# Multi-head attention on gathered embeddings, then quantized linear layer with residual

A Trainium2 kernel in raw Bass, and a series of changes to it. Each change is traced through the code, then its result is given.

The attention block covers 16 batches of four head groups, each step split into 16 units, and lists its dense products in tables (`PROLOGUE`, `FIRST`, `MID`, `LAST`, `EPILOGUE`) by group and slot. The tensor engine runs dense products, two score passes and the value product; the scalar engine takes the high half of many dense results and the exponentials, the vector engine the low halves, row maxima and layer norms, and GPSIMD the embedding gathers and sums of `probs`. The tensor, scalar and vector engines walk the same tables in the same order, and counted semaphores such as `dense_full`, `hi_ready`, `dense_done`, `ln1` and `s1_full` order them. `probs` also serves as staging for the output weights and the rotary tables before the batches start. A second block rescales the stored rows and the weight `wf`, rounds both to a coarse grid, multiplies them and adds a residual.

## The inputs

The reference program's inputs, by name, type and shape:

~~~text
x: int32 [16, 512]
L0_tok_weight: float32 [8000, 64]
L0_attn_Wq: float32 [512, 512]
L0_attn_bq: float32 [512]
L0_attn_Wk: float32 [512, 512]
L0_attn_bk: float32 [512]
L0_attn_Wv: float32 [512, 512]
L0_attn_bv: float32 [512]
L0_attn_Wo: float32 [512, 512]
L0_attn_bo: float32 [512]
L0_attn_spiral_weight: float32 [16]
L0_attn_helix_rotation: float32 [512]
L0_ffn_weight: float32 [512, 512]
L0_ffn_bias: float32 [512]
~~~

## The kernel

This version passes the check below. Parts that the changes do not touch are left out, as marked.

~~~python
from contextlib import ExitStack
import concourse.bass as bass
from concourse import mybir
ALU = mybir.AluOpType
ACT = mybir.ActivationFunctionType
AX_X = mybir.AxisListType.X
F32 = mybir.dt.float32
F32R = mybir.dt.float32r
BF16 = mybir.dt.bfloat16
I32 = mybir.dt.int32
U32 = mybir.dt.uint32
P = 128
B = 16
S = 512
E_DIM = 64
HEADS = 16
DH = S // HEADS
GH = 4
GROUPS = HEADS // GH
NT = S // P
STEPS = B * GROUPS
UNITS = GH * NT
DENSE_BANKS = 3
S2_BANKS = 2
AHEAD = 5
QK_ROWS = 3 * DH
QKM_ROWS = QK_ROWS + 2
EPS = 1e-5
FP8_RANGE = 448.0 * 0.8
MAGIC = 1.5 * 2.0 ** 23
DEN = 8
MID = [(0, 0, "v0"), (0, 1, "pq"), (0, 3, "pk"), (0, 4, "v1"), (0, 6, "v2"), (0, DEN, "den"), (0, 10, "v3"),
       (0, 12, "wo0"), (0, 13, "mt"), (0, 15, "wo1"),
       (1, 1, "pq"), (1, 2, "wo2"), (1, 4, "pk"), (1, 5, "wo3"), (1, 6, "mean"), (1, 7, "tu"), (1, DEN, "den"),
       (1, 9, "aq"), (1, 10, "h0_0"), (1, 11, "h0_1"), (1, 12, "mt"), (1, 12, "h0_2"), (1, 13, "h0_3"), (1, 15, "ak"),
       (2, 1, "tr"), (2, 3, "pq"), (2, 5, "pk"), (2, DEN, "den"), (2, 12, "mt"),
       (3, 1, "pq"), (3, 3, "pk"), (3, DEN, "den"), (3, 10, "av"), (3, 12, "mt")]
CENTER_AT = ((0, 14), (1, 1), (1, 4), (1, 7))
PREPARE = ("mean", "tu", "h0_0", "h0_1", "h0_2", "h0_3", "aq", "tr", "ak", "av")
WO = ("wo0", "wo1", "wo2", "wo3")
FIRST = [x for x in MID if x[2] not in WO and x[::2] != (0, "den")]
LAST = [x for x in MID if x[2] not in PREPARE and not (x[0] >= 2 and x[2] in ("pq", "pk")) and x[::2] != (3, "mt")]
PROLOGUE = [(0, 0, n) for n in ("mean", "tu", "h0_0", "h0_1", "h0_2", "h0_3", "aq", "tr", "ak")] + [
    (0, 0, "pq"), (0, 0, "pk"), (1, 0, "pq"), (1, 0, "pk"), (0, 0, "av"), (0, 0, "mt")]
EPILOGUE = [(0, 0, "den")] + [(0, 0, n) for n in WO]
ITEMS = {"prologue": PROLOGUE, "first": FIRST, "mid": MID, "last": LAST, "epilogue": EPILOGUE}
HI = ("pq", "pk", "mt", "tu", "tr", "aq", "ak", "av")
def bank_of(part, g, name):
    return [x[::2] for x in ITEMS[part]].index((g, name)) % DENSE_BANKS
def count(part, b, g, name, counts):
    def size(p, upto=None):
        return sum(1 for gg, _, n in ITEMS[p][:upto] if counts(p, gg, n))
# ... lines 53 to 62 left out
def number(part, b, g, name):
    return count(part, b, g, name, lambda *x: True)
def hi_number(part, b, g, name):
    return count(part, b, g, name, lambda p, gg, n: n in HI)
def bank_number(part, b, g, name):
    bank = bank_of(part, g, name)
    return count(part, b, g, name, lambda p, gg, n: bank_of(p, gg, n) == bank)
def s2_bank(i):
    return 1 if i == UNITS - 1 and UNITS % S2_BANKS == 1 else i % S2_BANKS
def s2_back(i):
    return next(n for n in range(1, UNITS + 1) if s2_bank((i - n) % UNITS) == s2_bank(i))
def items_at(part, g, slot):
    return [n for gg, ss, n in ITEMS[part] if gg == g and ss == slot]
def for_batches(eng, body):
# ... lines 77 to 82 left out
def stand_alone(eng, sem):
    eng.sem_inc(sem, 1)
def attention_block(nc, d, xc_dram, stats):
    with ExitStack() as ctx:
        def sb(name, shape, dt=F32):
            return ctx.enter_context(nc.sbuf_tensor(name, shape, dt))
        def pb(name, shape):
            return ctx.enter_context(nc.psum_tensor(name, shape, F32))
        def sem(name):
            return ctx.enter_context(nc.semaphore(name))
# ... lines 93 to 167 left out
        def wait_done(eng, part, b, g, name):
            eng.wait_ge(dense_done[bank_of(part, g, name)], bank_number(part, b, g, name))
        wo_stage = probs[:, 0, :, :]
        L = S + GROUPS
        flat = probs[:, 1:4, :, :].rearrange("p a h n -> p (a h n)")
        def region(i):
            return flat[:, i * L:(i + 1) * L]
        rot, spiral, cosr, sinr, turn, red = (region(i) for i in range(6))
        bias_in = region(6)
        ROT_LOADS = 4
        LOADS = 7
        @block.sync
        def _(sp):
# ... lines 181 to 210 left out
            def max_rows(part, b, g, slot):
                sp.wait_ge(hi_ready, hi_number(part, b, g, "mt"))
                sp.dma_start(q_stack[slot][QK_ROWS:QK_ROWS + 1, :, :].bitcast(F32), m_parts[0:GH, :].bitcast(F32)).then_inc(m_loaded, 16)
                wait_done(sp, part, b, g, "mt")
                sp.dma_start(q_stack[slot][QK_ROWS + 1:QKM_ROWS, :, :].bitcast(F32), m_parts[DH:DH + GH, :].bitcast(F32)).then_inc(m_loaded, 16)
            def store_xc(pb_, st):
                sp.wait_ge(xc_ready, NT * pb_ + st + 1)
# ... lines 218 to 223 left out
            def batch(part, b, parity):
                for g in range(GROUPS):
                    has = [n for gg, _, n in ITEMS[part] if gg == g]
                    if g == 0 and part != "last":
                        load_ids(b + 1)
                    if g == 1 and part != "first":
                        store_xc(b - 1, 1)
                    if "pq" in has:
                        stack_q(part, b, g, 4 * b + g + 2, (g + 2) % GROUPS)
                    if "pk" in has:
                        stack_k(part, b, g, 4 * b + g + 2, (g + 2) % GROUPS)
                    if g == 1 and part != "first":
                        for st in range(2, NT):
                            store_xc(b - 1, st)
                    if "mt" in has:
                        max_rows(part, b, g, (g + 1) % GROUPS)
                    if g == 0 and part != "first":
                        store_xc(b - 1, 0)
# ... lines 242 to 247 left out
        def _(pe):
# ... lines 249 to 272 left out
            def make_a(ps_d, n):
                for jt in range(NT):
                    last = pe.matmul(ps_d[:, :], cent2[:, jt, :, :].rearrange("p c e -> p (c e)"), w_in[n][:, jt, :],
                                     start=(jt == 0), stop=(jt == NT - 1))
                last.then_inc(dense_full, 1)
            def project(ps_d, n, nb, g):
                pe.wait_ge(xtop_ready, nb + 1)
                pe.matmul(ps_d[:, :], a_hi[n][:, g * P:(g + 1) * P], x_stk[:, :], start=True, stop=False)
                pe.matmul(ps_d[:, :], a_lo[n][:, g * P:(g + 1) * P], x_stk[:, :], start=False, stop=True).then_inc(dense_full, 1)
# ... lines 282 to 306 left out
            def scores_st(k, g, u, first):
                if u == 0:
                    pe.wait_ge(stack_loaded, 96 * (k + 1))
                if not (first and u < 2):
                    pe.wait_ge(max_done, UNITS * k + u - 1)
                j, st = u // NT, u % NT
                pe.matmul(ps_s1[:, u % 2, :], q_stack[g][0:QK_ROWS, j, st * P:(st + 1) * P], k_stack[g][0:QK_ROWS, j, :],
                          start=True, stop=True).then_inc(s1_full, 1)
# ... lines 315 to 334 left out
            def dense(part, b, parity, g, name):
                ps_d = open_dense(part, b, g, name)
                nb, npar = (0, 0) if part == "prologue" else (b + 1, 1 - parity)
                if name == "mean":
                    mean(ps_d, nb)
                elif name == "tu":
                    turn_e(ps_d, nb, False)
                elif name == "tr":
                    turn_e(ps_d, nb, True)
                elif name.startswith("h0_"):
                    h0_rows(ps_d, nb, npar, int(name[3]))
                elif name in ("aq", "ak", "av"):
                    if name == "aq":
                        wait_done(pe, part, b, 0 if part == "prologue" else 1, "mean")
                    make_a(ps_d, name[1])
                elif name in ("pq", "pk"):
                    if (part, g) == ("prologue", 0) or (part != "prologue" and g == 2):
                        wait_done(pe, part, b, 0 if part == "prologue" else 1, "a" + name[1])
                        wait_done(pe, part, b, 0 if part == "prologue" else 2, "tr")
                    if part == "prologue":
                        project(ps_d, name[1], 0, g)
                    else:
                        project(ps_d, name[1], b + (g + 2) // GROUPS, (g + 2) % GROUPS)
                elif name[0] == "v":
                    project_v(ps_d, int(name[1]))
                elif name == "mt":
                    if part == "prologue" or (part != "last" and g == GROUPS - 1):
                        wait_done(pe, part, b, 0 if part == "prologue" else 3, "av")
                    turn_max(ps_d, 0 if part == "prologue" else GROUPS * b + g + 1, 0 if part == "prologue" else (g + 1) % GROUPS)
                elif name == "den":
                    denominators(ps_d, STEPS - 1 if part == "epilogue" else GROUPS * b + g - 1)
                else:
                    out_proj(ps_d, B - 1 if part == "epilogue" else b - 1, 1 if part == "epilogue" else 1 - parity, int(name[2]))
            pe.wait_ge(consts, 2)
            pe.wait_ge(pool_const, 2)
            for g, _, name in PROLOGUE:
                if name == "aq":
                    pe.wait_ge(w_ready, 2)
                if name == "mt":
                    for u in range(UNITS):
                        scores_st(0, 0, u, True)
                dense("prologue", 0, 0, g, name)
            pe.wait_ge(wo_ready, 2)
            pe.wait_ge(pool_const, 2 + GROUPS)
            for u in range(AHEAD):
                scores_st(1, 1, u, False)
            def batch(part, b, parity):
                for g in range(GROUPS):
                    k = GROUPS * b + g
                    for i in range(UNITS):
                        for name in items_at(part, g, i):
                            dense(part, b, parity, g, name)
                        u = i + AHEAD
                        if u < UNITS and not (part == "last" and g + 1 >= GROUPS):
                            scores_st(k + 1, (g + 1) % GROUPS, u, False)
                        if u >= UNITS and not (part == "last" and g + 2 >= GROUPS):
                            scores_st(k + 2, (g + 2) % GROUPS, u - UNITS, False)
                        scores_ts(k, g, i, part == "first" and g == 0)
                        if i == 1 and not (part == "first" and g == 0):
                            times_v(k - 1, g - 1 if g else GROUPS - 1, NT - 1, False, part, b)
                        if i in (5, 9, 13):
                            times_v(k, g, (i - 5) // 4, part == "first" and g == 0, part, b)
            for_batches(pe, batch)
            times_v(STEPS - 1, GROUPS - 1, NT - 1, False)
            for g, _, name in EPILOGUE:
                dense("epilogue", B - 1, 1, g, name)
        @block.scalar
        def _(act):
            act.wait_ge(trig, 1)
            act.activation(cosr, cosr, ACT.Sin).then_inc(trig_act, 1)
            act.wait_ge(trig, 2)
            act.activation(sinr, sinr, ACT.Sin).then_inc(trig_act, 1)
            act.preload_act_table_set("natural_log_exp_and_others")
            def hi(part, b, g, name, out, bias=None):
                act.wait_ge(dense_full, number(part, b, g, name))
                src = ps_dense[bank_of(part, g, name)][0:out.shape[0], :]
                if bias is None:
                    act.copy(out, src).then_inc(hi_ready, 1)
                else:
                    act.activation(out, src, ACT.Identity, bias=bias).then_inc(hi_ready, 1)
            def dense(part, b, parity, g, name):
                nb, npar = (0, 0) if part == "prologue" else (b + 1, 1 - parity)
                if name in ("pq", "pk"):
                    gg = g if part == "prologue" else (g + 2) % GROUPS
                    kk = g if part == "prologue" else GROUPS * b + g + 2
                    if not (part == "prologue" and g == 0):
                        act.wait_ge(stack_loaded, 96 * kk)
                    out, bias = (q_hi, bq) if name == "pq" else (k_hi, bk)
                    hi(part, b, g, name, out[:, :], bias[:, gg:gg + 1])
                elif name == "tu":
                    hi(part, b, g, name, e_hi[npar][:, :])
                elif name == "tr":
                    if part != "prologue":
                        act.wait_ge(xtop_ready, nb)
                    hi(part, b, g, name, x_hi[:, :])
                elif name in ("aq", "ak", "av"):
                    hi(part, b, g, name, a_hi[name[1]][:, :])
                elif name == "mt":
                    if part != "prologue":
                        act.wait_ge(m_loaded, 32 * (GROUPS * b + g + 1))
                    hi(part, b, g, name, m_parts[0:GH, :])
                elif name[0] == "v":
                    tt = int(name[1])
                    if part != "first":
                        act.wait_ge(pv_done, NT * GROUPS * b - NT + tt + 1)
                    act.wait_ge(dense_full, number(part, b, g, name))
                    bank = bank_of(part, g, name)
                    act.copy(v_sb[:, tt, :], ps_dense[bank][:, :]).then_inc(dense_done[bank], 1)
                elif name == "den":
                    inverse_den(part, b, g)
            def inverse_den(part, b, g):
                k = STEPS - 1 if part == "epilogue" else GROUPS * b + g - 1
                if not (isinstance(k, int) and k == 0):
                    act.wait_ge(olo_done, k)
                act.wait_ge(dense_full, number(part, b, g, "den"))
                bank = bank_of(part, g, "den")
                act.activation(o_sb[:, :], ps_dense[bank][:, :], ACT.Ln).then_inc(dense_done[bank], 1)
                wait_done(act, part, b, g, "den")
                act.activation(o_sb[:, :], o_sb[:, :], ACT.Exp, scale=-1.0).then_inc(rden, 1)
            def rsqrt(nb):
                act.wait_ge(ln1, 10 * nb + 5)
                act.activation(ln1v[:, :], ve1[:, :], ACT.Ln).then_inc(rsq, 1)
                act.wait_ge(rsq, 2 * nb + 1)
                act.activation(y1[:, :], ln1v[:, :], ACT.Exp, scale=-0.5).then_inc(rsq, 1)
            def copy_raw(k, first):
                act.wait_ge(pv_done, NT * (k + 1))
                if not first:
                    act.wait_ge(o_scaled, k)
                act.copy(o_raw[:, :], ps_o[:, :]).then_inc(raw_copied, 1)
            def o_hi_part(part, b, g, k, gk):
                act.wait_ge(o_scaled, k + 1)
                if g == 1 and part in ("mid", "last"):
                    act.wait_ge(dense_full, number(part, b, 1, "wo3"))
                act.activation(o_hi[:, gk, :], o_sb[:, :], ACT.Identity, bias=bv[:, gk:gk + 1]).then_inc(ohi_done, 1)
            def center(pb_, st):
                act.wait_ge(ln2, 17 * pb_ + 4 * st + 3)
                act.wait_ge(xc_stored[st % 2], 16 + 16 * (NT // 2 * pb_ + st // 2))
                act.activation(xc[:, st % 2, :], h1[:, st % 2, :], ACT.Identity, bias=negm[:, st:st + 1]).then_inc(xc_ready, 1)
            def exp_unit(k, i, first):
                tt, j = i // GH, i % GH
                act.wait_ge(s2_full, UNITS * k + i + 1)
                if j == 0 and tt < NT - 1 and not first:
                    act.wait_ge(added, 3 * (k - 1) + tt + 1)
                act.activation(probs[:, tt, j, :], ps_s2[:, s2_bank(i), :], ACT.Exp).then_inc(exp_done, 1)
            for g, _, name in PROLOGUE:
                if name == "aq":
                    act.wait_ge(wo_loaded, 16)
                    act.copy(wo_hi[:, :, :], wo_stage).then_inc(wo_ready, 1)
                dense("prologue", 0, 0, g, name)
                if name == "h0_3":
                    rsqrt(0)
            def batch(part, b, parity):
                for g in range(GROUPS):
                    k = GROUPS * b + g
                    start = part == "first" and g == 0
                    for i in range(UNITS):
                        for name in items_at(part, g, i):
                            dense(part, b, parity, g, name)
                        if i == 3 and not start:
                            copy_raw(k - 1, part == "first" and g == 1)
                        if i == DEN + 2 and not start:
                            o_hi_part(part, b, g, k - 1, g - 1 if g else GROUPS - 1)
                        if g == 1 and i == 14 and part != "last":
                            rsqrt(b + 1)
                        if part != "first":
                            for st, at in enumerate(CENTER_AT):
                                if at == (g, i):
                                    center(b - 1, st)
                        exp_unit(k, i, start)
            act.wait_ge(w_ready, 2)
            act.wait_ge(wo_ready, 2)
            for_batches(act, batch)
            copy_raw(STEPS - 1, False)
# ... lines 508 to 512 left out
        def _(dve):
            dve.memset(ones_mean[:, :], 1.0 / S).then_inc(consts, 1)
            dve.memset(ones_den[:, :], 1.0).then_inc(consts, 1)
            dve.wait_ge(rot_loaded, 16 * ROT_LOADS)
            two_pi = 6.283185307179586
# ... lines 518 to 521 left out
            def link(ins):
                chain[0] += 1
                ins.then_inc(trig_dve, 1)
                dve.wait_ge(trig_dve, chain[0])
# ... lines 526 to 536 left out
            link(dve.scalar_tensor_tensor(red, cosr, float(DH) ** -0.5, spiral, ALU.mult, ALU.mult))
            def scale_weights():
                dve.wait_ge(trig_act, 2)
                dve.wait_ge(loaded, 16 * LOADS)
                for n, scale, bias, at in (("q", red, bq, 0), ("k", sinr, bk, GROUPS)):
                    dve.tensor_tensor(bias[:, :], bias_in[:, at:at + GROUPS], scale[:, S:L], ALU.mult)
                    dve.tensor_tensor(w_in[n][:, :, :], w_in[n][:, :, :],
                                      scale[:, 0:S].unsqueeze(1).to_broadcast([P, NT, S]), ALU.mult).then_inc(w_ready, 1)
            def lo(part, b, g, name, out, hi_tile, bias=None, rows=slice(0, P)):
                dve.wait_ge(hi_ready, hi_number(part, b, g, name))
                bank = bank_of(part, g, name)
                src = ps_dense[bank][rows, :]
                if bias is None:
                    dve.tensor_tensor(out, src, hi_tile.bitcast(F32), ALU.subtract).then_inc(dense_done[bank], 1)
                else:
                    dve.scalar_tensor_tensor(out, src, bias, hi_tile.bitcast(F32), ALU.add, ALU.subtract).then_inc(dense_done[bank], 1)
            def dense(part, b, parity, g, name):
                nb, npar = (0, 0) if part == "prologue" else (b + 1, 1 - parity)
                bank = bank_of(part, g, name)
                ps_d = ps_dense[bank]
                if name in ("pq", "pk"):
                    gg = g if part == "prologue" else (g + 2) % GROUPS
                    hi_t, lo_t, bias = (q_hi, q_lo, bq) if name == "pq" else (k_hi, k_lo, bk)
                    lo(part, b, g, name, lo_t[:, :], hi_t[:, :], bias[:, gg:gg + 1])
                elif name == "tu":
                    lo(part, b, g, name, e_lo[npar][:, :], e_hi[npar][:, :])
                elif name == "tr":
                    lo(part, b, g, name, x_stk[E_DIM:P, :], x_hi[E_DIM:P, :], rows=slice(E_DIM, P))
                elif name in ("aq", "ak", "av"):
                    lo(part, b, g, name, a_lo[name[1]][:, :], a_hi[name[1]][:, :])
                elif name == "mt":
                    lo(part, b, g, name, m_parts[DH:DH + GH, :], m_parts[0:GH, :], rows=slice(0, GH))
                elif name == "mean":
                    dve.wait_ge(dense_full, number(part, b, g, name))
                    dve.tensor_tensor(cent2[:, :, :, :], emb[:, :, :].unsqueeze(2).to_broadcast([P, NT, 2, E_DIM]),
                                      ps_d[:, 0:E_DIM].unsqueeze(1).unsqueeze(1).to_broadcast([P, NT, 2, E_DIM]),
                                      ALU.subtract).then_inc(dense_done[bank], 1)
                elif name.startswith("h0_"):
                    st = int(name[3])
                    dve.wait_ge(dense_full, number(part, b, g, name))
                    dve.bn_stats(bn1[:, st, :], ps_d[:, :]).then_inc(dense_done[bank], 1)
                    if st == NT - 1:
                        variance(part, b, g, nb)
                elif name in WO:
                    h1_rows(ps_d, bank, part, b, g, int(name[2]))
            def variance(part, b, g, nb):
                wait_done(dve, part, b, g, "h0_3")
                stand_alone(dve, dve_waited)
                for st in range(NT):
                    dve.bn_aggr(mv1[:, st, :], bn1[:, st, :]).then_inc(ln1, 1)
                dve.wait_ge(ln1, 10 * nb + 4)
                dve.tensor_scalar(ve1[:, :], mv1[:, :, 1], EPS, None, ALU.add).then_inc(ln1, 1)
            def newton(nb):
                dve.wait_ge(rsq, 2 * (nb + 1))
                dve.tensor_tensor(t1[:, :], y1[:, :], y1[:, :], ALU.mult).then_inc(ln1, 1)
                dve.wait_ge(ln1, 10 * nb + 6)
                dve.tensor_tensor(ln1v[:, :], t1[:, :], ve1[:, :], ALU.mult).then_inc(ln1, 1)
                dve.wait_ge(ln1, 10 * nb + 7)
                dve.tensor_scalar(t1[:, :], ln1v[:, :], -0.5, 1.5, ALU.mult, ALU.add).then_inc(ln1, 1)
                dve.wait_ge(ln1, 10 * nb + 8)
                dve.scalar_tensor_tensor(r8[:, :], y1[:, :], 0.125, t1[:, :], ALU.mult, ALU.mult).then_inc(ln1, 1)
                dve.wait_ge(ln1, 10 * nb + 9)
                dve.tensor_tensor(emb2[:, :, :, :], emb[:, :, :].unsqueeze(2).to_broadcast([P, NT, 2, E_DIM]),
                                  r8[:, :].unsqueeze(2).unsqueeze(2).to_broadcast([P, NT, 2, E_DIM]),
                                  ALU.mult).then_inc(ln1, 1)
            def row_max(k, g, u):
                dve.wait_ge(s1_full, UNITS * k + u + 1)
                j, st = u // NT, u % NT
                dve.tensor_reduce(negmax[:, g % 2, st, j:j + 1], ps_s1[:, u % 2, :], AX_X, ALU.max, negate=True).then_inc(max_done, 1)
            def scale_o(k):
                dve.wait_ge(rden, k + 1)
                dve.wait_ge(raw_copied, k + 1)
                dve.tensor_tensor(o_sb[:, :], o_raw[:, :], o_sb[:, :], ALU.mult).then_inc(o_scaled, 1)
            def o_lo_part(k, gk):
                dve.wait_ge(ohi_done, k + 1)
                dve.scalar_tensor_tensor(o_lo[:, gk, :], o_sb[:, :], bv[:, gk:gk + 1], o_hi[:, gk, :].bitcast(F32),
                                         ALU.add, ALU.subtract).then_inc(olo_done, 1)
            def h1_rows(ps_d, bank, part, b, g, st):
                pb_ = B - 1 if part == "epilogue" else b - 1
                if st:
                    centered_max(pb_, st - 1)
                dve.wait_ge(dense_full, number(part, b, g, f"wo{st}"))
                dve.tensor_tensor(h1[:, st % 2, :], ps_d[:, :], bo[:, :], ALU.add).then_inc(dense_done[bank], 1)
                wait_done(dve, part, b, g, f"wo{st}")
                dve.bn_stats(bn2[:, :], h1[:, st % 2, :]).then_inc(ln2, 1)
                dve.wait_ge(ln2, 17 * pb_ + 4 * st + 1)
                stand_alone(dve, dve_waited)
                dve.bn_aggr(mv2[:, st, 0:2], bn2[:, :]).then_inc(ln2, 1)
                dve.wait_ge(ln2, 17 * pb_ + 4 * st + 2)
                dve.tensor_scalar(negm[:, st:st + 1], mv2[:, st, 0:1], -1.0, None, ALU.mult).then_inc(ln2, 1)
            def centered_max(pb_, st):
                dve.wait_ge(xc_ready, NT * pb_ + st + 1)
                dve.tensor_reduce(mv2[:, st, 2:3], xc[:, st % 2, :], AX_X, ALU.max, apply_absolute_value=True).then_inc(ln2, 1)
            def keep_stats(pb_):
                dve.wait_ge(ln2, 17 * pb_ + 16)
                dve.tensor_copy(stats[:, bass.ds(12 * pb_, 12)], mv2[:, :, :].rearrange("p t c -> p (t c)")).then_inc(ln2, 1)
            for g, _, name in PROLOGUE:
                if name == "h0_0":
                    scale_weights()
                if name == "av":
                    dve.wait_ge(wo_loaded, 16)
                    dve.wait_ge(wo_ready, 1)
                    dve.tensor_tensor(wo_lo[:, :, :], wo_stage, wo_hi[:, :, :].bitcast(F32), ALU.subtract).then_inc(wo_ready, 1)
                if name == "tr":
                    newton(0)
                if name == "mt":
                    for u in range(UNITS):
                        row_max(0, 0, u)
                dense("prologue", 0, 0, g, name)
            for u in range(AHEAD):
                row_max(1, 1, u)
            def batch(part, b, parity):
                for g in range(GROUPS):
                    k = GROUPS * b + g
                    start = part == "first" and g == 0
                    for i in range(UNITS):
                        u = i + AHEAD
                        if u < UNITS and not (part == "last" and g + 1 >= GROUPS):
                            row_max(k + 1, (g + 1) % GROUPS, u)
                        if u >= UNITS and not (part == "last" and g + 2 >= GROUPS):
                            row_max(k + 2, (g + 2) % GROUPS, u - UNITS)
                        for name in items_at(part, g, i):
                            dense(part, b, parity, g, name)
                        if i == DEN + 1 and not start:
                            scale_o(k - 1)
                        if i == DEN + 3 and not start:
                            o_lo_part(k - 1, g - 1 if g else GROUPS - 1)
                        if g == 1 and i == 15 and part != "last":
                            newton(b + 1)
                        if g == 1 and i == 8 and part != "first":
                            centered_max(b - 1, NT - 1)
                            keep_stats(b - 1)
            for_batches(dve, batch)
            scale_o(STEPS - 1)
            o_lo_part(STEPS - 1, GROUPS - 1)
            for st in range(NT):
                dense("epilogue", B - 1, 1, 0, f"wo{st}")
            centered_max(B - 1, NT - 1)
            keep_stats(B - 1)
        @block.gpsimd
        def _(pool):
            pool.memset(ident[:, :], 0.0).then_inc(pool_const, 1)
            pool.wait_ge(pool_const, 1)
            pool.affine_select(out=ident[:, :], in_=ident[:, :], compare_op=ALU.not_equal, fill=1.0, base=0,
                               pattern=[[-1, P]], channel_multiplier=1).then_inc(pool_const, 1)
            def gather(nb, first):
                pool.wait_ge(ids_loaded, 16 * (nb + 1))
                if not first:
                    pool.wait_ge(ln1, 10 * nb)
                    pool.wait_ge(emb2_ready, nb)
                    stand_alone(pool, pool_waited)
                for tt in range(NT):
                    pool.indirect_dma_start(emb[:, tt, :], None, d["table"],
                                            bass.IndirectOffsetOnAxis(ap=ids[:, tt:tt + 1].bitcast(U32), axis=0)).then_inc(gathered, 16)
            def double(part, b, nb, first):
                pool.wait_ge(gathered, 16 * NT * (nb + 1))
                if not first:
                    if part == "first":
                        pool.wait_ge(dense_full, number("prologue", 0, 0, "tr"))
                    else:
                        pool.wait_ge(dense_full, number("mid", b - 1, 2, "tr"))
                stand_alone(pool, pool_waited)
                pool.tensor_scalar(emb2[:, :, :, :], emb[:, :, :].unsqueeze(2).to_broadcast([P, NT, 2, E_DIM]),
                                   1.0, 0.0, ALU.mult, ALU.add).then_inc(emb2_ready, 1)
            def stack_e(part, b, g, nb, par):
                pool.wait_ge(hi_ready, hi_number(part, b, g, "tu"))
                stand_alone(pool, pool_waited)
                pool.tensor_scalar(e_stk8[par][0:E_DIM, :], e_hi[par][0:E_DIM, :].bitcast(F32), 0.125, 0.0,
                                   ALU.mult, ALU.add).then_inc(stk8_ready, 1)
                wait_done(pool, part, b, g, "tu")
                pool.wait_ge(stk8_ready, 2 * nb + 1)
                if part != "prologue":
                    pool.wait_ge(added, 3 * (GROUPS * b + 1))
                stand_alone(pool, pool_waited)
                pool.tensor_scalar(e_stk8[par][E_DIM:P, :], e_lo[par][E_DIM:P, :].bitcast(F32), 0.125, 0.0,
                                   ALU.mult, ALU.add).then_inc(stk8_ready, 1)
                pool.wait_ge(stk8_ready, 2 * (nb + 1))
            def stack_x(part, b, g, nb):
                pool.wait_ge(hi_ready, hi_number(part, b, g, "tr"))
                stand_alone(pool, pool_waited)
                pool.tensor_scalar(x_stk[0:E_DIM, :], x_hi[0:E_DIM, :].bitcast(F32), 1.0, 0.0,
                                   ALU.mult, ALU.add).then_inc(xtop_ready, 1)
            def add(k, a):
                pool.wait_ge(pv_done, NT * k + a + 2)
                if a:
                    pool.wait_ge(added, 3 * k + a)
                pool.tensor_tensor(probs[:, a + 1, :, :], probs[:, a, :, :], probs[:, a + 1, :, :], ALU.add).then_inc(added, 1)
            gather(0, True)
            pool.wait_ge(pool_const, 2)
            for slot in range(GROUPS):
                pool.memset(k_stack[slot][QK_ROWS:QKM_ROWS, :, :].bitcast(F32), 1.0).then_inc(pool_const, 1)
            pool.wait_ge(pool_const, 2 + GROUPS)
            double("prologue", 0, 0, True)
            stack_e("prologue", 0, 0, 0, 0)
            stack_x("prologue", 0, 0, 0)
            def batch(part, b, parity):
                for g in range(GROUPS):
                    k = GROUPS * b + g
                    if g == 2 and part != "last":
                        stack_x(part, b, g, b + 1)
                    if not (part == "first" and g == 0):
                        add(k - 1, 2)
                    if g == 1 and part != "last":
                        double(part, b, b + 1, False)
                    if g == 1 and part != "last":
                        stack_e(part, b, g, b + 1, 1 - parity)
                    add(k, 0)
                    add(k, 1)
                    if g == 0 and part != "last":
                        gather(b + 1, False)
            for_batches(pool, batch)
            add(STEPS - 1, 2)
def linear_block(nc, d, xc_dram, stats, out):
    with ExitStack() as ctx:
        def sb(name, shape, dt=F32):
            return ctx.enter_context(nc.sbuf_tensor("lin_" + name, shape, dt))
        def pb(name, shape, dt=F32):
            return ctx.enter_context(nc.psum_tensor("lin_" + name, shape, dt))
        def sem(name):
            return ctx.enter_context(nc.semaphore("lin_" + name))
        TILES = B * NT
        BUFS = 4
# ... lines 759 to 808 left out
        def half(t, h):
            return t[:, h * NT // 2:(h + 1) * NT // 2, :]
        def stages(it, m, mid):
            return [(it - n if mid or 0 <= it - n < B else None) for n in range(3)]
        block = ctx.enter_context(nc.Block())
        @block.sync
        def _(sp):
            sp.dma_start(wf[:, :, :], d["wf"].rearrange("(t p) n -> p t n", p=P)).then_inc(w_loaded, 16)
            sp.dma_start(fb[:, :], d["fb_row"].partition_broadcast(P).rearrange("p a n -> p (a n)")).then_inc(fb_loaded, 16)
            def load(b, i, n):
                sp.dma_start(x[i][:, :, :], xc_dram[b].rearrange("t p n -> p t n")).then_inc(x_loaded[i], 16)
# ... lines 820 to 834 left out
        def _(act):
            act.wait_ge(f_dve, 1)
            act.activation(row["f_ln"][:, :], row["f_ve"][:, :], ACT.Ln).then_inc(f_act, 1)
            act.wait_ge(f_act, 1)
            act.activation(row["f_y"][:, :], row["f_ln"][:, :], ACT.Exp, scale=-0.5).then_inc(f_act, 1)
            act.wait_ge(scales_ready, 1)
            for t in range(NT):
                last = act.activation(wf_y[:, t, :], wf[:, t, :], ACT.Identity, scale=sc[:, 3:4])
            last.then_inc(f_act, 1)
            def body(it, m, mid=False):
                a, bb, _ = stages(it, m, mid)
# ... lines 846 to 853 left out
                if bb is not None:
                    for st in range(NT):
                        act.wait_ge(turned, NT * bb + st + 1)
                        if st == 0 and (mid or bb >= 2):
                            act.wait_ge(f_full, NT * (bb - 1))
                        act.copy(qt[(m + 1) % 2][:, st, :], ps_t[:, st, 0:S]).then_inc(qt_ready, 1)
                if a is not None:
                    act.wait_ge(y_ready, NT * (it + 1))
# ... lines 862 to 864 left out
            def x_count(it, m):
                return (it - m % BUFS) * (16 // BUFS) + 16
            iterations(act, body)
        @block.vector
        def _(dve):
            steps = [0]
            def link(ins):
                steps[0] += 1
                ins.then_inc(f_dve, 1)
                dve.wait_ge(f_dve, steps[0])
# ... lines 875 to 878 left out
            for i in range(3):
                link(dve.memset(sel3[i * DH:i * DH + 1, :], 1.0))
            dve.wait_ge(f_act, 2)
            link(dve.tensor_tensor(row["f_t"][:, :], row["f_y"][:, :], row["f_y"][:, :], ALU.mult))
            link(dve.tensor_tensor(row["f_t2"][:, :], row["f_t"][:, :], row["f_ve"][:, :], ALU.mult))
            link(dve.tensor_scalar(row["f_t"][:, :], row["f_t2"][:, :], -0.5, 1.5, ALU.mult, ALU.add))
            link(dve.tensor_tensor(row["f_r"][:, :], row["f_y"][:, :], row["f_t"][:, :], ALU.mult))
            link(dve.tensor_tensor(row["f_t"][:, :], row["f_r"][:, :], st3[:, :, 2], ALU.mult))
            link(dve.tensor_reduce(am[:, 0:1], row["f_t"][:, :], AX_X, ALU.max))
            dve.wait_ge(w_loaded, 16)
            link(dve.tensor_reduce(am[:, 1:2], wf[:, :, :].rearrange("p t n -> p (t n)"), AX_X, ALU.max, apply_absolute_value=True))
            dve.tensor_copy(amr[:, :], am[:, :]).then_inc(set_up, 1)
            dve.wait_ge(f_pool, 3)
            link(dve.tensor_scalar(sc[:, 0:1], amr[:, 0:1], 1.0 / FP8_RANGE, None, ALU.mult))
            link(dve.tensor_tensor(sc[:, 6:7], amr[:, 0:1], amr[:, 1:2], ALU.max))
            link(dve.tensor_scalar(sc[:, 1:2], sc[:, 6:7], 1.0 / FP8_RANGE, None, ALU.mult))
            dve.reciprocal(sc[:, 2:4], sc[:, 0:2]).then_inc(scales_ready, 1)
            link(dve.tensor_tensor(sc[:, 4:5], sc[:, 0:1], sc[:, 1:2], ALU.mult))
            link(dve.reciprocal(sc[:, 5:6], sc[:, 4:5]))
            link(dve.tensor_scalar(a_mean[:, :, 0, :], row["f_r"][:, :].rearrange("p (b t) -> p b t", t=NT), sc[:, 2:3], None, ALU.mult))
            link(dve.tensor_copy(a_mean[:, :, 1, :], st3[:, :, 0].rearrange("p (b t) -> p b t", t=NT)))
            def mask(out, src):
                return dve.tensor_scalar(out.bitcast(U32), src.bitcast(U32), 0x7F800000, None, ALU.bitwise_and)
            def shifter(out, src):
                return dve.tensor_scalar(out, src, 2.0 ** -6, 1.5 * 2.0 ** 20, ALU.max, ALU.mult)
            dve.wait_ge(fb_loaded, 16)
            link(dve.tensor_scalar(fb_r[:, :], fb[:, :], sc[:, 5:6], None, ALU.mult))
            link(dve.tensor_copy(fb_h[:, :], fb_r[:, :]))
            link(dve.tensor_copy(fb3[0:DH, :], fb_r[0:DH, :]))
            link(dve.tensor_tensor(fb[:, :], fb_r[:, :], fb_h[:, :], ALU.subtract))
            dve.wait_ge(f_act, 3)
            link(mask(wf_c[:, :, :], wf_y[:, :, :]))
            link(shifter(wf_c[:, :, :], wf_c[:, :, :]))
            link(dve.tensor_tensor(wf_y[:, :, :], wf_y[:, :, :], wf_c[:, :, :], ALU.add))
            link(dve.tensor_tensor(wf_q[:, :, :], wf_y[:, :, :], wf_c[:, :, :], ALU.subtract))
            link(dve.tensor_copy(fb3[DH:2 * DH, :], fb[DH:2 * DH, :]))
            link(dve.tensor_copy(fb_h[:, :], fb[:, :]))
            link(dve.tensor_tensor(fb_r[:, :], fb[:, :], fb_h[:, :], ALU.subtract))
            dve.tensor_copy(fb3[2 * DH:3 * DH, :], fb_r[2 * DH:3 * DH, :]).then_inc(wq_done, 1)
            def body(it, m, mid=False):
                a, bb, cc = stages(it, m, mid)
                if a is not None:
                    dve.tensor_copy(cur[:, m % BUFS, :, :].rearrange("p c t -> p (c t)"),
                                    a_mean[:, :, :, :].rearrange("p b c t -> p (b c t)")[:, bass.ds(2 * NT * it, 2 * NT)]).then_inc(cur_ready, 1)
                if bb is not None:
                    for h in range(2):
                        dve.wait_ge(rounded, 2 * bb + h + 1)
                        if h == 0 and (mid or bb >= 2):
                            dve.wait_ge(turned, NT * (bb - 1))
                        dve.tensor_tensor(half(q[(m + 1) % 2], h), half(y[(m + 1) % 2], h), half(c[(m + 1) % 2], h),
                                          ALU.subtract).then_inc(q_ready, 1)
                if a is not None:
                    for h in range(2):
                        dve.wait_ge(y_ready, NT * it + NT // 2 * (h + 1))
                        if h == 0 and (mid or it >= 2):
                            dve.wait_ge(q_ready, 2 * (it - 1))
                        mask(half(c[m % 2], h), half(y[m % 2], h)).then_inc(masked, 1)
                    for h in range(2):
                        dve.wait_ge(masked, 2 * it + h + 1)
                        shifter(half(c[m % 2], h), half(c[m % 2], h)).then_inc(c_ready, 1)
                if cc is not None:
                    for st in range(NT):
# ... lines 941 to 945 left out
                        dve.scalar_tensor_tensor(o[m % 2][:, st, :], ps_f[:, st, :], sc[:, 4:5], x[(m - 2) % BUFS][:, st, :],
                                                 ALU.mult, ALU.add).then_inc(o_ready, 1)
            iterations(dve, body)
        @block.gpsimd
        def _(pool):
# ... lines 951 to 956 left out
            def body(it, m, mid=False):
                a, _, _ = stages(it, m, mid)
                if a is not None:
                    for h in range(2):
                        pool.wait_ge(c_ready, 2 * it + h + 1)
                        pool.tensor_tensor(half(y[m % 2], h), half(y[m % 2], h), half(c[m % 2], h), ALU.add).then_inc(rounded, 1)
            iterations(pool, body)
        @block.tensor
# ... lines 965 to 989 left out
def tower(nc, d, out):
    with ExitStack() as ctx:
        stats = ctx.enter_context(nc.sbuf_tensor("stats", [P, B * NT * 3], F32))
        xc_dram = nc.dram_tensor("xc_dram", (B, NT, P, S), F32, kind="Internal").ap()
        attention_block(nc, d, xc_dram, stats)
        linear_block(nc, d, xc_dram, stats, out)
def kernel(**inputs):
# ... lines 997 to 1001 left out
    def by_dim(v):
        return v.reshape((GROUPS, GH, DH) + v.shape[1:]).swapaxes(1, 2).reshape(v.shape)
    def cols(v):
        return v.reshape(GROUPS, P).T
# ... lines 1006 to 1017 left out
    d = {n[3:]: nc.dram_tensor(n, v.shape, mybir.dt.from_np(v.dtype), kind="ExternalInput").ap() for n, v in arrays.items()}
    out = nc.dram_tensor("out", (B, S, S), F32, kind="ExternalOutput").ap()
# ... lines 1020 to 1023 left out
~~~

## The check

Each version is built for the chip and then run in the instruction-level simulator with its race detector on. The run must end, and the outputs must be finite and agree with the reference within bounds. A version can fail by a data race (a PSUM bank conflict among them), a semaphore race, a deadlock, NaN or inf, wrong values, a read of memory that it has not written, or a refusal by the build. The simulator fills memory that was never written with NaN and refuses most reads of bytes that still belong to an earlier tile.

## Change 1, to the kernel above

This one passes the check and is taken as given; a later change starts from it.

~~~diff
--- before.py
+++ after.py
@@ -32,8 +32,8 @@
 MID = [(0, 0, "v0"), (0, 1, "pq"), (0, 3, "pk"), (0, 4, "v1"), (0, 6, "v2"), (0, DEN, "den"), (0, 10, "v3"),
        (0, 12, "wo0"), (0, 13, "mt"), (0, 15, "wo1"),
        (1, 1, "pq"), (1, 2, "wo2"), (1, 4, "pk"), (1, 5, "wo3"), (1, 6, "mean"), (1, 7, "tu"), (1, DEN, "den"),
-       (1, 9, "aq"), (1, 10, "h0_0"), (1, 11, "h0_1"), (1, 12, "mt"), (1, 12, "h0_2"), (1, 13, "h0_3"), (1, 15, "ak"),
-       (2, 1, "tr"), (2, 3, "pq"), (2, 5, "pk"), (2, DEN, "den"), (2, 12, "mt"),
+       (1, 9, "h0_0"), (1, 10, "h0_1"), (1, 11, "h0_2"), (1, 12, "mt"), (1, 13, "h0_3"), (1, 14, "aq"),
+       (2, 0, "tr"), (2, 1, "ak"), (2, 3, "pq"), (2, 5, "pk"), (2, DEN, "den"), (2, 12, "mt"),
        (3, 1, "pq"), (3, 3, "pk"), (3, DEN, "den"), (3, 10, "av"), (3, 12, "mt")]
 CENTER_AT = ((0, 14), (1, 1), (1, 4), (1, 7))
 PREPARE = ("mean", "tu", "h0_0", "h0_1", "h0_2", "h0_3", "aq", "tr", "ak", "av")
@@ -349,7 +349,7 @@
                     make_a(ps_d, name[1])
                 elif name in ("pq", "pk"):
                     if (part, g) == ("prologue", 0) or (part != "prologue" and g == 2):
-                        wait_done(pe, part, b, 0 if part == "prologue" else 1, "a" + name[1])
+                        wait_done(pe, part, b, 0 if part == "prologue" else {"pq": 1, "pk": 2}[name], "a" + name[1])
                         wait_done(pe, part, b, 0 if part == "prologue" else 2, "tr")
                     if part == "prologue":
                         project(ps_d, name[1], 0, g)
@@ -375,7 +375,6 @@
                         scores_st(0, 0, u, True)
                 dense("prologue", 0, 0, g, name)
             pe.wait_ge(wo_ready, 2)
-            pe.wait_ge(pool_const, 2 + GROUPS)
             for u in range(AHEAD):
                 scores_st(1, 1, u, False)
             def batch(part, b, parity):
@@ -405,6 +404,8 @@
             act.wait_ge(trig, 2)
             act.activation(sinr, sinr, ACT.Sin).then_inc(trig_act, 1)
             act.preload_act_table_set("natural_log_exp_and_others")
+            act.wait_ge(wo_loaded, 16)
+            act.copy(wo_hi[:, :, :], wo_stage).then_inc(wo_ready, 1)
             def hi(part, b, g, name, out, bias=None):
                 act.wait_ge(dense_full, number(part, b, g, name))
                 src = ps_dense[bank_of(part, g, name)][0:out.shape[0], :]
@@ -477,9 +478,6 @@
                     act.wait_ge(added, 3 * (k - 1) + tt + 1)
                 act.activation(probs[:, tt, j, :], ps_s2[:, s2_bank(i), :], ACT.Exp).then_inc(exp_done, 1)
             for g, _, name in PROLOGUE:
-                if name == "aq":
-                    act.wait_ge(wo_loaded, 16)
-                    act.copy(wo_hi[:, :, :], wo_stage).then_inc(wo_ready, 1)
                 dense("prologue", 0, 0, g, name)
                 if name == "h0_3":
                     rsqrt(0)
@@ -633,6 +631,10 @@
             for g, _, name in PROLOGUE:
                 if name == "h0_0":
                     scale_weights()
+                if name == "tu":
+                    for slot in range(GROUPS):
+                        last = dve.memset(k_stack[slot][QK_ROWS:QKM_ROWS, :, :].bitcast(F32), 1.0)
+                    last.then_inc(consts, 1)
                 if name == "av":
                     dve.wait_ge(wo_loaded, 16)
                     dve.wait_ge(wo_ready, 1)
@@ -722,10 +724,6 @@
                     pool.wait_ge(added, 3 * k + a)
                 pool.tensor_tensor(probs[:, a + 1, :, :], probs[:, a, :, :], probs[:, a + 1, :, :], ALU.add).then_inc(added, 1)
             gather(0, True)
-            pool.wait_ge(pool_const, 2)
-            for slot in range(GROUPS):
-                pool.memset(k_stack[slot][QK_ROWS:QKM_ROWS, :, :].bitcast(F32), 1.0).then_inc(pool_const, 1)
-            pool.wait_ge(pool_const, 2 + GROUPS)
             double("prologue", 0, 0, True)
             stack_e("prologue", 0, 0, 0, 0)
             stack_x("prologue", 0, 0, 0)
~~~

## Change 2, on top of change 1

~~~diff
--- before.py
+++ after.py
@@ -375,6 +375,7 @@
                         scores_st(0, 0, u, True)
                 dense("prologue", 0, 0, g, name)
             pe.wait_ge(wo_ready, 2)
+            pe.wait_ge(consts, 3)
             for u in range(AHEAD):
                 scores_st(1, 1, u, False)
             def batch(part, b, parity):
@@ -404,8 +405,6 @@
             act.wait_ge(trig, 2)
             act.activation(sinr, sinr, ACT.Sin).then_inc(trig_act, 1)
             act.preload_act_table_set("natural_log_exp_and_others")
-            act.wait_ge(wo_loaded, 16)
-            act.copy(wo_hi[:, :, :], wo_stage).then_inc(wo_ready, 1)
             def hi(part, b, g, name, out, bias=None):
                 act.wait_ge(dense_full, number(part, b, g, name))
                 src = ps_dense[bank_of(part, g, name)][0:out.shape[0], :]
@@ -478,6 +477,9 @@
                     act.wait_ge(added, 3 * (k - 1) + tt + 1)
                 act.activation(probs[:, tt, j, :], ps_s2[:, s2_bank(i), :], ACT.Exp).then_inc(exp_done, 1)
             for g, _, name in PROLOGUE:
+                if name == "aq":
+                    act.wait_ge(wo_loaded, 16)
+                    act.copy(wo_hi[:, :, :], wo_stage).then_inc(wo_ready, 1)
                 dense("prologue", 0, 0, g, name)
                 if name == "h0_3":
                     rsqrt(0)
~~~

The change adds a tensor-engine wait for `consts` to reach 3 after the prologue and returns the scalar copy into `wo_hi` to just before `aq`. Two things are to be checked: whether the third `consts` increment covers all four `k_stack` memsets before any matmul reads those rows, and whether `wo_hi` is written before `wo_lo` is computed and before `probs` overwrites `wo_stage`.

`consts` gets two increments from the `ones_mean` and `ones_den` memsets. At "tu" four `k_stack` memsets follow, with `last.then_inc(consts, 1)` on the fourth. The Trainium skill's PSUM page states that the VectorE queue is a strict FIFO, and its VectorE page gives a memset one cycle per element. With `GH` × `S` = 2048 elements per partition, the third memset's tail lands well before the fourth completes. Prologue `scores_st` reads rows `0:QK_ROWS`, 0 to 95; `scores_ts` is called only in `batch`, behind `pe.wait_ge(consts, 3)`. The count of 3 covers all four slots.

The scalar engine waits for `wo_loaded`, copies `wo_stage` and brings `wo_ready` to 1. "aq" is the seventh entry of `PROLOGUE`; before it `rsqrt(0)` needs `ln1` at 5, from the sixth. The vector engine subtracts at "av", the fourteenth, behind `dve.wait_ge(wo_ready, 1)`, giving 2. The first `exp_unit` overwrites `probs[:, 0, 0, :]` only behind `act.wait_ge(wo_ready, 2)`, when both reads of `wo_stage` are over.

Verdict: it passes the check.

Result: the version passed the check.

## Change 3, to the kernel above

~~~diff
--- before.py
+++ after.py
@@ -892,7 +892,7 @@
             link(dve.tensor_scalar(sc[:, 0:1], amr[:, 0:1], 1.0 / FP8_RANGE, None, ALU.mult))
             link(dve.tensor_tensor(sc[:, 6:7], amr[:, 0:1], amr[:, 1:2], ALU.max))
             link(dve.tensor_scalar(sc[:, 1:2], sc[:, 6:7], 1.0 / FP8_RANGE, None, ALU.mult))
-            dve.reciprocal(sc[:, 2:4], sc[:, 0:2]).then_inc(scales_ready, 1)
+            link(dve.reciprocal(sc[:, 2:4], sc[:, 0:2]))
             link(dve.tensor_tensor(sc[:, 4:5], sc[:, 0:1], sc[:, 1:2], ALU.mult))
             link(dve.reciprocal(sc[:, 5:6], sc[:, 4:5]))
             link(dve.tensor_scalar(a_mean[:, :, 0, :], row["f_r"][:, :].rearrange("p (b t) -> p b t", t=NT), sc[:, 2:3], None, ALU.mult))
@@ -901,16 +901,16 @@
                 return dve.tensor_scalar(out.bitcast(U32), src.bitcast(U32), 0x7F800000, None, ALU.bitwise_and)
             def shifter(out, src):
                 return dve.tensor_scalar(out, src, 2.0 ** -6, 1.5 * 2.0 ** 20, ALU.max, ALU.mult)
+            link(dve.tensor_scalar(wf_y[:, :, :], wf[:, :, :], sc[:, 3:4], None, ALU.mult))
+            link(mask(wf_c[:, :, :], wf_y[:, :, :]))
+            link(shifter(wf_c[:, :, :], wf_c[:, :, :]))
+            link(dve.tensor_tensor(wf_y[:, :, :], wf_y[:, :, :], wf_c[:, :, :], ALU.add))
+            link(dve.tensor_tensor(wf_q[:, :, :], wf_y[:, :, :], wf_c[:, :, :], ALU.subtract))
             dve.wait_ge(fb_loaded, 16)
             link(dve.tensor_scalar(fb_r[:, :], fb[:, :], sc[:, 5:6], None, ALU.mult))
             link(dve.tensor_copy(fb_h[:, :], fb_r[:, :]))
             link(dve.tensor_copy(fb3[0:DH, :], fb_r[0:DH, :]))
             link(dve.tensor_tensor(fb[:, :], fb_r[:, :], fb_h[:, :], ALU.subtract))
-            dve.wait_ge(f_act, 3)
-            link(mask(wf_c[:, :, :], wf_y[:, :, :]))
-            link(shifter(wf_c[:, :, :], wf_c[:, :, :]))
-            link(dve.tensor_tensor(wf_y[:, :, :], wf_y[:, :, :], wf_c[:, :, :], ALU.add))
-            link(dve.tensor_tensor(wf_q[:, :, :], wf_y[:, :, :], wf_c[:, :, :], ALU.subtract))
             link(dve.tensor_copy(fb3[DH:2 * DH, :], fb[DH:2 * DH, :]))
             link(dve.tensor_copy(fb_h[:, :], fb[:, :]))
             link(dve.tensor_tensor(fb_r[:, :], fb[:, :], fb_h[:, :], ALU.subtract))
~~~

The change computes the scaled `wf_y` on the vector engine, moves the `wf_q` rounding ahead of the `fb` work, and makes the `sc[:, 2:4]` reciprocal increment `f_dve` instead of `scales_ready`. Two things are to be checked: whether every write of `wf_y` is ordered against the rounding steps that use it, and whether every remaining wait on `scales_ready` can be met.

On the vector engine `wf_y` is now written by a `tensor_scalar` from `wf`, read by `mask`, rewritten by the add and read by the subtraction into `wf_q`. Each step goes through `link`, which waits on `f_dve` before the next, so these are ordered among themselves. The scalar engine keeps its four `act.activation(wf_y[:, t, :], wf[:, t, :], ACT.Identity, scale=sc[:, 3:4])` writes, while the diff drops `dve.wait_ge(f_act, 3)`. The rounding no longer waits for those writes, which is a fault, but they stand behind `act.wait_ge(scales_ready, 1)`.

That wait was fed by `dve.reciprocal(sc[:, 2:4], sc[:, 0:2]).then_inc(scales_ready, 1)`. Inside `link` the same reciprocal gets `ins.then_inc(f_dve, 1)`, so `scales_ready` stays at 0 against 1. The vector engine passes its own `f_dve` wait and goes on.

The scalar queue stands at the wait for good, with `iterations(act, body)` behind it. No `qt` copy runs, `qt_ready` stays at 0, and the stray `wf_y` writes are never reached. The block cannot end: it deadlocks.

Verdict: it deadlocks.

Result: the version deadlocked.

~~~text
DeadlockException: Deadlock detected!
simulate(): machine quiescent with 64 timeline(s) still parked — deadlock:
  core 0 I-7078: parked on SemWait { wait: SyncWait { sync_type: semaphore, id: 164, ant_name: Some("lin_o_ready"), wait_mode: sem_ge_imm, wait_value: Some(4), wait_reg: None }, receive_overhead_ns: 0 }
  core 0 I-7189: parked on SemWait { wait: SyncWait { sync_type: semaphore, id: 153, ant_name: Some("lin_scales_ready"), wait_mode: sem_ge_imm, wait_value: Some(1), wait_reg: None }, receive_overhead_ns: 8 }
  core 0 I-7190: parked on DeviceAcquire { device: Engine { engine: Activation, component: WAIT_STAGE }, role: OTHER, parts: DeviceParts { mask: 65535, mode: 0 } }
  core 0 I-7191: parked on DeviceAcquire { device: Engine { engine: Activation, component: WAIT_STAGE }, role: OTHER, parts: DeviceParts { mask: 65535, mode: 0 } }
[cut]
~~~

## Change 4, to the kernel above

~~~diff
--- before.py
+++ after.py
@@ -32,8 +32,8 @@
 MID = [(0, 0, "v0"), (0, 1, "pq"), (0, 3, "pk"), (0, 4, "v1"), (0, 6, "v2"), (0, DEN, "den"), (0, 10, "v3"),
        (0, 12, "wo0"), (0, 13, "mt"), (0, 15, "wo1"),
        (1, 1, "pq"), (1, 2, "wo2"), (1, 4, "pk"), (1, 5, "wo3"), (1, 6, "mean"), (1, 7, "tu"), (1, DEN, "den"),
-       (1, 9, "aq"), (1, 10, "h0_0"), (1, 11, "h0_1"), (1, 12, "mt"), (1, 12, "h0_2"), (1, 13, "h0_3"), (1, 15, "ak"),
-       (2, 1, "tr"), (2, 3, "pq"), (2, 5, "pk"), (2, DEN, "den"), (2, 12, "mt"),
+       (1, 9, "h0_0"), (1, 10, "h0_1"), (1, 11, "h0_2"), (1, 12, "mt"), (1, 13, "h0_3"), (1, 14, "aq"),
+       (2, 0, "tr"), (2, 1, "ak"), (2, 3, "pq"), (2, 5, "pk"), (2, DEN, "den"), (2, 12, "mt"),
        (3, 1, "pq"), (3, 3, "pk"), (3, DEN, "den"), (3, 10, "av"), (3, 12, "mt")]
 CENTER_AT = ((0, 14), (1, 1), (1, 4), (1, 7))
 PREPARE = ("mean", "tu", "h0_0", "h0_1", "h0_2", "h0_3", "aq", "tr", "ak", "av")
@@ -349,7 +349,7 @@
                     make_a(ps_d, name[1])
                 elif name in ("pq", "pk"):
                     if (part, g) == ("prologue", 0) or (part != "prologue" and g == 2):
-                        wait_done(pe, part, b, 0 if part == "prologue" else 1, "a" + name[1])
+                        wait_done(pe, part, b, 0 if part == "prologue" else {"pq": 1, "pk": 2}[name], "a" + name[1])
                         wait_done(pe, part, b, 0 if part == "prologue" else 2, "tr")
                     if part == "prologue":
                         project(ps_d, name[1], 0, g)
~~~

The change reorders the `MID` items so that the `h0_` rows precede `aq`, `tr` moves to slot 0 of group 2 and `ak` follows it, with the `pk` wait adjusted. Two things are to be checked: whether `rsqrt` and `newton` can finish before `tr` needs `emb2`, and whether `pq` and `pk` in group 2 wait for the right `aq`, `ak` and `tr` counts.

In group 1 the vector queue takes "h0_3" in slot 13, where `variance` adds four `bn_aggr` increments and one `tensor_scalar` increment, bringing `ln1` to 10 * nb + 5. The scalar queue takes "aq" in slot 14 and then `rsqrt(b + 1)`, which waits for that count. `newton(b + 1)` follows in slot 15 of the vector queue; "tr" is in slot 0 of group 2 on the tensor, scalar and vector queues. Ahead of `newton` stand waits on "h0_3" (slot 13), "aq" (14) and the `scores_st` of slot 15. A tensor engine standing at "tr" has issued all of these, so it holds up nothing that `newton` needs.

`bank_of` looks up the pair `(g, name)`. The list now holds "aq" in group 1, "tr" and "ak" in group 2. In group 2 "pq" asks for "aq" in group 1, "pk" for "ak" in group 2, and both for "tr" in group 2. Each `dense_done` rises on `lo`, itself behind `hi_ready`, so both halves exist; the top rows of `x_stk` have their own wait, `pe.wait_ge(xtop_ready, nb + 1)` in `project`. "tr" and "ak", slots 0 and 1, precede slots 3 and 5 on the vector queue, so the waits are met.

Verdict: it passes the check.

Result: the version passed the check.
